# A change to a kernel

A Trainium2 kernel in raw Bass. Each change is traced through the code before it is run; then its result is given, and at the end why.

## The inputs

From the reference program:

~~~python
kernel_name = 'mk_flamingo_gated_d1_seqx_r2_0164e8'
~~~

The reference program's inputs, by name, type and shape:

~~~text
x: float32 [4, 2048, 512]
ctx_768: float32 [4, 77, 384]
g_xattn: float32 [1]
g_ffn: float32 [1]
L0_xattn_Wq: float32 [512, 1024]
L0_xattn_Wk: float32 [384, 1024]
L0_xattn_Wv: float32 [384, 1024]
L0_xattn_Wo: float32 [1024, 512]
L0_xattn_bo: float32 [512]
L0_ffn_W: float32 [8, 512, 512]
L0_ffn_b: float32 [8, 512]
L0_ffn_logits: float32 [8]
L0_ffn_u: float32 [8]
~~~

## The kernel

This version passes the check below. Parts that the changes do not touch are left out, as marked.

~~~python
from contextlib import ExitStack
import concourse.bass as bass
from concourse import mybir
ALU = mybir.AluOpType
ACT = mybir.ActivationFunctionType
AX = mybir.AxisListType
F32 = mybir.dt.float32
F16 = mybir.dt.float16
U32 = mybir.dt.uint32
P = 128
HEADS = 16
DH = 64
# ... lines 13 to 15 left out
PROB_BITS = 14
WF_BITS = 13
FLOOR = 1e-15
def flamingo_layer(nc, x, ctx_in, g_xattn, g_ffn, wq, wk, wv, wo, bo, ffn_w, ffn_b, logits, u, out):
    B, SQ, D = x.shape
    _, J, CD = ctx_in.shape
    ID = HEADS * DH
    HJ = HEADS * J
    NOPS = ffn_w.shape[0]
    KT = D // P
    CT = CD // P
    HP = ID // P
    BJ = B * J
    NQ = SQ // P
    NC = -(-HJ // P)
    PW = 2 * J
    BODY = (NC - 1) * P
    TAIL = HJ - BODY
    TH = TAIL // 2
# ... lines 35 to 39 left out
    BANKS = [(h, min(h + HB, HEADS)) for h in range(0, HEADS, HB)]
# ... lines 41 to 44 left out
    with ExitStack() as stack:
        def sb(name, shape, dt=F32):
            return stack.enter_context(nc.sbuf_tensor(name, shape, dt))
        def sem(name):
            return stack.enter_context(nc.semaphore(name))
        class Carve:
            def __init__(self, base):
                self.base, self.at = base, 0
            def take(self, words):
                self.at += words
                return self.base[:, self.at - words:self.at]
        A_WORDS = B * HJ
        SLOT_WORDS = B * KEYS // 2
# ... lines 58 to 62 left out
        wo_raw = fold_area[:, (KT - 1) * SLOT_WORDS:(KT - 1) * SLOT_WORDS + HP * D].rearrange("p (h n) -> p h n", h=HP)
# ... lines 64 to 67 left out
        bias = c.take(2 * D).rearrange("p (k n) -> p k n", k=2)
# ... lines 69 to 71 left out
        wf_again = last_slot[:, 2 * D:6 * D].rearrange("p (k n) -> p k n", k=KT)
# ... lines 73 to 75 left out
        slots = [slot(t) for t in range(KT)]
        vw_area = sb("vw_area", [P, KT * SLOT_WORDS])
        vw = vw_area[:, :].bitcast(F16).rearrange("p (t b c n) -> p t b c n", t=KT, b=B, n=P)
        c = Carve(vw_area)
        wv_raw = c.take(CT * ID).rearrange("p (k n) -> p k n", k=CT)
        ctx_raw = c.take(B * CD)[0:J, :].rearrange("p (b n) -> p b n", b=B)
        assert c.at <= SLOT_WORDS
        c.at = SLOT_WORDS
        wf_raw = c.take(KT * D).rearrange("p (k n) -> p k n", k=KT)
        c.at = 2 * SLOT_WORDS
        wk_raw = c.take(CT * ID).rearrange("p (k n) -> p k n", k=CT)
        ctxT = c.take(CT * BJ).rearrange("p (k n) -> p k n", k=CT)
        assert c.at <= 3 * SLOT_WORDS
        c.at = 3 * SLOT_WORDS
        wq_raw = c.take(KT * ID).rearrange("p (k n) -> p k n", k=KT)
        assert c.at <= 4 * SLOT_WORDS
        early = sb("early", [P, 8 * D])
        c = Carve(early)
        xs = c.take(D).bitcast(F16).rearrange("p (s n) -> p s n", s=2)
        xin = c.take(4 * D).rearrange("p (r n) -> p r n", r=4)
        xT = c.take(2 * D).bitcast(F16).rearrange("p (r s k n) -> p r s k n", r=2, s=2, k=KT)
        xn = c.take(D)
        c.at = 3 * D
        vT = c.take(HP * BJ).rearrange("p (h n) -> p h n", h=HP)
        assert c.at <= 8 * D
        c.at = 3 * D
        k_stage = c.take(2 * BJ).rearrange("p (e n) -> p e n", e=2)
        assert c.at <= 5 * D
        late = sb("late", [P, HP * D + HP * BJ])
        c = Carve(late)
        kT = c.take(HP * BJ).rearrange("p (h n) -> p h n", h=HP)
        wqT = c.take(HP * D).rearrange("p (h n) -> p h n", h=HP)
        c.at -= 4 * BJ
        v_stage = c.take(4 * BJ).rearrange("p (r e n) -> p r e n", r=2, e=2)
        c = Carve(late)
        x2s = c.take(D).bitcast(F16).rearrange("p (s n) -> p s n", s=2)
        probs = c.take(HJ)
        ps = c.take(KEYS // 2).bitcast(F16)
        pT = c.take(KEYS // 2).bitcast(F16).rearrange("p (c n) -> p c n", n=P)
        wf_split = c.take(KT * D).bitcast(F16).rearrange("p (s k n) -> p s k n", s=2, k=KT)
        assert c.at <= HP * D + HP * BJ
        pT_last = fold_area[:, 0:KEYS // 2].bitcast(F16).rearrange("p (c n) -> p c n", n=P)
        ident = sb("ident", [P, P])
        pick_area = sb("pick_area", [P, 88])
        pick, pick_idx = pick_area[0:1, 0:80], pick_area[0:1, 80:88].bitcast(U32)
# ... lines 121 to 123 left out
        VV, WO, KK, WQ, WF = range(5)
# ... lines 125 to 127 left out
        scale_v, scale_q, scale_f, back_o = red[:, 40:41], red[:, 41:42], red[:, 42:43], red[:, 43:44]
# ... lines 129 to 133 left out
        gates, gate_in = cst[:, 4:6], cst[:, 6:8]
# ... lines 135 to 139 left out
        banks = stack.enter_context(nc.psum_tensor("banks", [P, 8, 512], F32))
        s_ps = [banks[:, 0:3, :], banks[:, 5:8, :]]
        o_ps, f_ps = banks[:, 3, :], banks[:, 4, :]
        ctx_loaded, wf_loaded, small_loaded, gates_loaded, bias_loaded, wf_reloaded = (
            sem("ctx_loaded"), sem("wf_loaded"), sem("small_loaded"), sem("gates_loaded"), sem("bias_loaded"), sem("wf_reloaded"))
        wv_loaded, wo_loaded, wq_loaded, wk_loaded = ([sem(f"{w}_loaded{n}") for n in range(2)] for w in ("wv", "wo", "wq", "wk"))
        ident_zero, ident_ready, floor_set, consts_set, pads_set = (
            sem("ident_zero"), sem("ident_ready"), sem("floor_set"), sem("consts_set"), sem("pads_set"))
        ctxT_done, ctxT_copied = sem("ctxT_done"), sem("ctxT_copied")
        v_done, v_copied, v_scaled, v_scaled_end = sem("v_done"), sem("v_copied"), sem("v_scaled"), sem("v_scaled_end")
        k_done, k_copied = sem("k_done"), sem("k_copied")
# ... lines 151 to 157 stand in the diff
        v_staged, v_stage_hi, v_stage_lo = sem("v_staged"), sem("v_stage_hi"), sem("v_stage_lo")
        k_staged, k_stage_hi, k_stage_lo = sem("k_staged"), sem("k_stage_hi"), sem("k_stage_lo")
        vw_turned = [sem(f"vw_turned{t}") for t in range(KT)]
        pick_step, idx_ready, gate_ready = sem("pick_step"), sem("idx_ready"), sem("gate_ready")
        exp_scale_ready, o_scale_ready, f_scale_ready, bias_ready = (
            sem("exp_scale_ready"), sem("o_scale_ready"), sem("f_scale_ready"), sem("bias_ready"))
        x_loaded = [sem(f"x_loaded{r}") for r in range(B)]
        turn_due = sem("turn_due")
        out_stored = [sem(f"out_stored{r}") for r in range(2)]
        x_stats, x_var, ve1_ready, x_rstd, xn_ready, res_ready = (
            sem("x_stats"), sem("x_var"), sem("ve1_ready"), sem("x_rstd"), sem("xn_ready"), sem("res_ready"))
# ... lines 169 to 180 left out
        def valid(q):
            return not isinstance(q, int) or 0 <= q < NQ
        def nth(q, b, per=1):
            return q * (B * per) + b * per
        def positive(q, b, back):
            return not isinstance(q, int) or q * B + b - back >= 0
        def is_last(q, b):
            return isinstance(q, int) and q * B + b == NT - 1
        def is_first(q, b):
            return isinstance(q, int) and (q, b) == (0, 0)
# ... lines 191 to 202 left out
        def steps(eng, step):
            for n in range(FIRST):
                step(*tile(0, 0, n))
            with eng.Fori(FIRST // B, FIRST // B + LOOPS) as q:
                for n in range(B):
                    step(*tile(q, FIRST % B, n))
            for n in range(FIRST + LOOPS * B, NT + 3):
# ... lines 210 to 220 stand in the diff
        def staged(u):
# ... lines 222 to 227 stand in the diff
            return highs_after(u) + (u + 1) // HP * (LOWS - 1)
        def pair_banks(first):
            return banks[:, first:first + 2, 0:BJ].rearrange("p e (b j) -> p e b j", b=B)
        def pair_of_stage(stage):
            return stage.rearrange("p e (b j) -> p e b j", b=B)
        def pair_of_heads(cols):
            return cols.rearrange("p b (e j) -> p e b j", e=2)
        def one_bank(first, e, start, stop):
            return banks[:, first + e, 0:BJ].rearrange("p (b j) -> p b j", b=B)[:, :, start:stop]
        LAST_LOWS = [(0, 0, BODY - (HP - 1) * PW, LOW), (0, BODY - (HP - 1) * PW, J, TAIL),
                     (1, 0, BODY + TH - (HJ - J), TAIL), (1, BODY + TH - (HJ - J), J, LOW + TAIL - TH)]
        def low(lo, value, scale, hi):
            return nc.vector.scalar_tensor_tensor(out=lo, in0=value, scalar=scale, in1=hi, op0=ALU.mult, op1=ALU.subtract)
        @block.sync
        def _(sp):
            sp.dma_start(ctx_raw, ctx_in.rearrange("b j d -> j b d")).then_inc(ctx_loaded, 16)
            sp.dma_start(pick[0:1, 0:NOPS], logits.rearrange("(a n) -> a n", a=1)).then_inc(small_loaded, 16)
            sp.dma_start(pick[0:1, 8:8 + NOPS], u.rearrange("(a n) -> a n", a=1)).then_inc(small_loaded, 16)
            for n in range(2):
                cols = slice(n * ID // 2, (n + 1) * ID // 2)
                sp.dma_start(wv_raw[:, :, cols], wv.rearrange("(k p) n -> p k n", p=P)[:, :, cols]).then_inc(wv_loaded[n], 16)
# ... lines 249 to 260 stand in the diff
            for r in range(2):
                sp.dma_start(xin[:, r, :], x[r, 0:P, :]).then_inc(x_loaded[r], 16)
            def due(semaphore, count):
                sp.wait_ge(semaphore, count)
                sp.sem_inc(turn_due, 1)
            def turn_x(q1, b1):
                due(x_lo, nth(q1, b1) + 1)
                if positive(q1, b1, 2):
                    due(s_done, nth(q1, b1, len(BANKS)) - len(BANKS))
# ... lines 270 to 279 stand in the diff
                sp.wait_ge(vwT_tail, t + 1)
                sp.wait_ge(vwT_lo, lows_after((t + 1) * HP - 1))
                sp.wait_ge(v_stage_lo, staged_before((t + 1) * HP))
                if t == 0:
                    sp.wait_ge(v_done, HP)
                    sp.wait_ge(ctxT_done, B)
                if t == 1:
                    sp.wait_ge(parts_ready[WF], 1)
                if t == 2:
                    sp.wait_ge(k_done, HP)
                if t == 3:
                    sp.wait_ge(wqT_done, HP)
                    sp.wait_ge(parts_ready[WQ], 2)
                for b in range(B):
                    sp.dma_start_transpose(vw[:, t, b, :, :], slots[t][:, b, :]).then_inc(vw_turned[t], 16)
            turn_values(0)
            turn_values(1)
            sp.wait_ge(vwT_done, 2 * UNITS)
            turn_x(0, 0)
# ... lines 299 to 309 stand in the diff
                q3, b3 = tile(q, b, -3)
                ql, bl = tile(q, b, 3)
                def store():
                    sp.wait_ge(out_ready, nth(q3, b3) + 1)
                    sp.dma_start(out[b3, bass.ds(q3 * P, P), :], outb[:, b3 % 2, :]).then_inc(out_stored[b3 % 2], 16)
                if valid(q3) and valid(q):
                    store()
                if valid(q2):
                    if positive(q2, b2, 1) and not is_last(q2, b2):
# ... lines 319 to 322 left out
                                           x2s.rearrange("p s n -> p (s n)")).then_inc(x2T_turned, 16)
                if valid(q3) and not valid(q):
# ... lines 325 to 333 stand in the diff
                    turned = probs_place(q, b)
                    if not positive(q, b, 1):
# ... lines 336 to 338 left out
                    for piece in early:
                        for s, half_ready in enumerate((p_hi, p_lo)):
# ... lines 341 to 344 left out
                    if early:
                        sp.dma_start_transpose(turned[:, EARLY:NC, :], ps[:, EARLY * P:LOW]).then_inc(pT_parts[2], 16)
# ... lines 347 to 354 stand in the diff
        @block.gpsimd
        def _(pool):
            nc.gpsimd.memset(ident[:, :], 0.0).then_inc(ident_zero, 1)
            pool.wait_ge(ident_zero, 1)
            nc.gpsimd.affine_select(out=ident[:, :], in_=ident[:, :], compare_op=ALU.not_equal, fill=1.0, base=0,
                                    pattern=[[-1, P]], channel_multiplier=1).then_inc(ident_ready, 1)
            pool.dma_start(gate_in[:, 0:1], g_xattn.rearrange("(a n) -> a n", a=1).to_broadcast([P, 1])).then_inc(gates_loaded, 16)
            pool.dma_start(gate_in[:, 1:2], g_ffn.rearrange("(a n) -> a n", a=1).to_broadcast([P, 1])).then_inc(gates_loaded, 16)
# ... lines 363 to 366 left out
            def x_scale(q1, b1):
                pool.wait_ge(x_var, nth(q1, b1) + 1)
                nc.gpsimd.tensor_tensor(ve1, mv1[:, 1:2], eps, ALU.add).then_inc(ve1_ready, 1)
                pool.wait_ge(ve1_ready, nth(q1, b1) + 1)
                nc.gpsimd.tensor_tensor(rstd1, ve1, neg_half, ALU.pow).then_inc(x_rstd, 1)
            def residual(q1, b1):
                if positive(q1, b1, 4):
                    pool.wait_ge(out_ready, nth(q1, b1) - 3)
                nc.gpsimd.tensor_tensor(res[:, b1, :], xin[:, b1, :], bias[:, 0, :], ALU.add).then_inc(res_ready, 1)
            for t in range(KT):
                nc.gpsimd.memset(slots[t].rearrange("p b (s n) -> p (b s) n", s=2)[:, :, BODY + TAIL + TH:LOW], 0.0).then_inc(pads_set, 1)
            def staged_value(n):
                t, h = divmod((n + 1) * STAGED_EACH - 1, HP)
                value = pair_of_stage(v_stage[:, n % 2, :, :])
                hi, lo = (pair_of_heads(slots[t][:, :, at + h * PW:at + (h + 1) * PW]) for at in (0, LOW))
                pool.wait_ge(v_staged, n + 1)
                nc.gpsimd.tensor_copy(hi, value).then_inc(v_stage_hi, 1)
                pool.wait_ge(v_stage_hi, n + 1)
                nc.gpsimd.tensor_tensor(lo, value, hi, ALU.subtract).then_inc(v_stage_lo, 1)
            def staged_key(n):
                turn, h = divmod((n + 1) * STAGED_EACH - 1, HP)
                k = K_ORDER[turn]
                value = pair_of_stage(k_stage)
                hi, lo = (pair_of_heads(a_split[k][:, s, :, h * PW:(h + 1) * PW]) for s in range(2))
                if k < KT - 1:
                    pool.wait_ge(vw_turned[k], 16 * B)
                pool.wait_ge(k_staged, n + 1)
                nc.gpsimd.tensor_copy(hi, value).then_inc(k_stage_hi, 1)
                pool.wait_ge(k_stage_hi, n + 1)
# ... lines 396 to 427 stand in the diff
                first, second, third = (isinstance(q, int) and q * B + b == n for n in range(3))
                if valid(q2):
                    pool.wait_ge(x2_var, nth(q2, b2) + 1)
                    nc.gpsimd.tensor_tensor(ve2, mv2[:, 1:2], eps, ALU.add).then_inc(ve2_ready, 1)
                    pool.wait_ge(ve2_ready, nth(q2, b2) + 1)
                    nc.gpsimd.tensor_tensor(rstd2, ve2, neg_half, ALU.pow).then_inc(x2_rstd, 1)
# ... lines 434 to 443 stand in the diff
                if valid(q1) and not first and not second:
                    residual(q1, b1)
                if valid(q2):
                    pool.wait_ge(x2n_ready, nth(q2, b2) + 1)
                    nc.gpsimd.tensor_tensor(res[:, b2, :], res[:, b2, :], bias[:, 1, :], ALU.add).then_inc(x2b_ready, 1)
            steps(pool, step)
        @block.scalar
        def _(act):
# ... lines 452 to 464 left out
            nc.scalar.activation(gates, gate_in, ACT.Tanh).then_inc(gate_ready, 1)
            def x_high(q1, b1):
                act.wait_ge(xn_ready, nth(q1, b1) + 1)
                if positive(q1, b1, 1):
                    act.wait_ge(xT_turned, nth(q1, b1, 16))
                nc.scalar.activation(xs[:, 0, :], xn, ACT.Copy, scale=2.0 ** XN_BITS).then_inc(x_hi, 1)
            for h in range(0, HP, 2):
                act.wait_ge(v_done, h + 2)
                nc.scalar.copy(vT[:, h:h + 2, :], banks[:, h:h + 2, 0:BJ]).then_inc(v_copied, 1)
# ... lines 474 to 479 stand in the diff
            copy_k(0)
            def value_high(t, h):
                u = t * HP + h
                act.wait_ge(vwT_done, 2 * (u + 1))
                if staged(u):
# ... lines 485 to 506 stand in the diff
                for h in range(HP):
                    v = turn * HP + h
                    act.wait_ge(a_done, 2 * (v + 1))
                    if staged(v):
                        n = staged_before(v)
                        if n:
                            act.wait_ge(k_stage_lo, n)
# ... lines 514 to 523 stand in the diff
                q2, b2 = tile(q, b, -2)
                if valid(q2):
                    act.wait_ge(x2n_ready, nth(q2, b2) + 1)
                    if positive(q2, b2, 1):
                        act.wait_ge(x2T_turned, nth(q2, b2, 16))
                    nc.scalar.activation(x2s[:, 0, :], x2n, ACT.Copy, scale=2.0 ** XN_BITS).then_inc(x2_hi, 1)
                first = is_first(q, b)
                if valid(q):
                    exponentials(q, b, 0)
                if valid(q1) and not first:
                    x_high(q1, b1)
                if valid(q):
# ... lines 536 to 538 left out
                    for piece in pieces(q, b):
                        probs_high(q, b, piece)
# ... lines 541 to 547 stand in the diff
            def exponentials(q, b, k):
                cols = slice(BANKS[k][0] * J, BANKS[k][1] * J)
                act.wait_ge(shifted, nth(q, b, NB) + k + 1)
                nc.scalar.activation(probs[:, cols], probs[:, cols], ACT.Exp, scale=exp_scale).then_inc(exp_done, 1)
            def probs_high(q, b, piece):
                h0, h1 = heads_of(piece)
                act.wait_ge(p_ready, pieces_done(q, b, piece))
                if piece[0] == 0 and positive(q, b, 1):
# ... lines 556 to 561 left out
                nc.scalar.activation(ps[:, h0 * J:h1 * J], probs[:, h0 * J:h1 * J], ACT.Copy,
                                     scale=2.0 ** PROB_BITS).then_inc(p_hi, 1)
            steps(act, step)
        @block.vector
        def _(dve):
# ... lines 567 to 579 left out
            def part(m, n, data):
                return nc.vector.tensor_reduce(part_of(m, n), data, AX.XY, ALU.max, apply_absolute_value=True).then_inc(parts_ready[m], 1)
            def largest(m):
                dve.wait_ge(parts_ready[m], PARTS[m])
                nc.vector.reduce_max(amax[:, m:m + 1], parts_of(m), AX.X).then_inc(amax_ready[m], 1)
# ... lines 585 to 592 left out
            def x_moments(q1, b1):
                dve.wait_ge(x_loaded[b1], nth(q1, 0, 4) + 16)
                nc.vector.bn_stats(bn1, xin[:, b1, :]).then_inc(x_stats, 1)
            def x_variance():
                nc.vector.bn_aggr(mv1, bn1).then_inc(x_var, 1)
            def x_normalized(q1, b1):
                dve.wait_ge(x_rstd, nth(q1, b1) + 1)
                nc.vector.tensor_scalar(xn, xin[:, b1, :], mv1[:, 0:1], rstd1, ALU.subtract, ALU.mult).then_inc(xn_ready, 1)
# ... lines 601 to 606 left out
            def key_part(n):
                dve.wait_ge(k_copied, n + 1)
                part(KK, n, kT[:, 2 * n:2 * n + 2, :])
            dve.wait_ge(floor_set, 1)
            value_part(0)
            for n in range(2):
                dve.wait_ge(wo_loaded[n], 16)
                part(WO, n, wo_raw[:, n * HP // 2:(n + 1) * HP // 2, :])
# ... lines 615 to 620 stand in the diff
            power_of_two(VV, 4)
            dve.wait_ge(pow_step[WO], 3)
            dve.wait_ge(pow_step[VV], 3)
            nc.vector.scalar_tensor_tensor(out=scale_v, in0=rcp[:, VV:VV + 1], scalar=2.0 ** FOLD_BITS, in1=rcp[:, WO:WO + 1],
                                           op0=ALU.mult, op1=ALU.mult).then_inc(scale_v_ready, 1)
            dve.wait_ge(scale_v_ready, 1)
            for h0, h1 in ((0, 2), (2, 5)):
                nc.vector.tensor_scalar(vT[:, h0:h1, :], vT[:, h0:h1, :], scale_v, None, ALU.mult).then_inc(v_scaled, 1)
            def value_low(t, h):
# ... lines 630 to 636 stand in the diff
                    nc.vector.tensor_tensor(pair_of_heads(slots[t][:, :, LOW + h * PW:LOW + (h + 1) * PW]), pair_banks(first),
                                            pair_of_heads(slots[t][:, :, cols]), ALU.subtract).then_inc(vwT_lo, 1)
                else:
                    for e, start, stop, beyond in LAST_LOWS:
                        key = (HEADS - 2 + e) * J
                        nc.vector.tensor_tensor(slots[t][:, :, key + beyond + start:key + beyond + stop], one_bank(first, e, start, stop),
                                                slots[t][:, :, key + start:key + stop], ALU.subtract).then_inc(vwT_lo, 1)
# ... lines 644 to 664 stand in the diff
                        dve.wait_ge(pow_step[WQ], 3)
# ... lines 666 to 679 stand in the diff
                for h in range(HP):
                    v = turn * HP + h
                    cols = slice(h * PW, (h + 1) * PW)
                    if not staged(v):
# ... lines 684 to 706 stand in the diff
                                           in1=pow2[:, WQ:WQ + 1], op0=ALU.mult, op1=ALU.mult).then_inc(exp_scale_ready, 1)
            nc.vector.scalar_tensor_tensor(out=back_o, in0=pow2[:, VV:VV + 1], scalar=back * 2.0 ** -PROB_BITS,
                                           in1=pow2[:, WO:WO + 1], op0=ALU.mult, op1=ALU.mult).then_inc(o_scale_ready, 1)
            dve.wait_ge(gate_ready, 1)
            nc.vector.scalar_tensor_tensor(out=f_scale, in0=pow2[:, WF:WF + 1], scalar=2.0 ** (-WF_BITS - XN_BITS),
                                           in1=gates[:, 1:2], op0=ALU.mult, op1=ALU.mult).then_inc(f_scale_ready, 1)
            dve.wait_ge(o_scale_ready, 1)
            nc.vector.tensor_tensor(o_scale, back_o, gates[:, 0:1], ALU.mult).then_inc(o_scale_ready, 1)
# ... lines 715 to 717 left out
            def step(q, b):
# ... lines 719 to 722 left out
                def maxima(k):
                    h0, h1 = BANKS[k]
                    dve.wait_ge(s_done, nth(q, b, NB) + k + 1)
                    nc.vector.reduce_max(mx[:, h0:h1], by_head(s_ps[b % 2][:, k, 0:(h1 - h0) * J]), AX.X).then_inc(mx_ready, 1)
                def shift(k):
                    h0, h1 = BANKS[k]
# ... lines 729 to 731 left out
                def softmax(piece):
                    h0, h1 = heads_of(piece)
# ... lines 734 to 742 left out
                def probs_low(piece):
                    h0, h1 = heads_of(piece)
# ... lines 745 to 815 left out
        def _(pe):
            def split_products(ps, lhs, rhs, first, last):
                for n, (l, r) in enumerate(((0, 0), (0, 1), (1, 0))):
                    mm = nc.tensor.matmul(ps, lhs(l), rhs(r), start=first and n == 0, stop=last and n == 2)
# ... lines 820 to 822 left out
            for b in range(B):
                for k in range(CT):
                    mm = nc.tensor.transpose(banks[:, b, k * J:(k + 1) * J], ctx_raw[:, b, k * P:(k + 1) * P], ident[0:J, 0:J])
                mm.then_inc(ctxT_done, 1)
            pe.wait_ge(ctxT_copied, B)
            for h in range(HP):
                if h % (HP // 2) == 0:
                    pe.wait_ge(wv_loaded[h // (HP // 2)], 16)
                for k in range(CT):
                    mm = nc.tensor.matmul(banks[:, h, 0:BJ], wv_raw[:, k, h * P:(h + 1) * P], ctxT[:, k, :],
# ... lines 833 to 837 left out
            def keys_of(h):
                if h % (HP // 2) == 0:
                    pe.wait_ge(wk_loaded[h // (HP // 2)], 16)
                if h == 2:
                    pe.wait_ge(v_copied, HP // 2)
                if h >= 4 and h % 2 == 0:
                    pe.wait_ge(k_copied, h // 2)
                for k in range(CT):
                    mm = nc.tensor.matmul(banks[:, k_bank(h), 0:BJ], wk_raw[:, k, h * P:(h + 1) * P], ctxT[:, k, :],
                                          start=k == 0, stop=k == CT - 1)
                mm.then_inc(k_done, 1)
            pe.wait_ge(v_copied, 2)
            spread(WO, 0)
            pe.wait_ge(parts_ready[VV], 2)
# ... lines 852 to 866 stand in the diff
                else:
                    pe.wait_ge(a_lo, highs_after(v))
            def unit(first, weights, data, t, h, done):
                for e in range(2):
                    rows = slice(DH * e, DH * e + DH)
                    nc.tensor.matmul(banks[:, first + e, 0:BJ], weights[rows, h, t * P:(t + 1) * P], data[rows, h, :],
                                     start=True, stop=True).then_inc(done, 1)
# ... lines 874 to 881 stand in the diff
                    if u == 1:
                        pe.wait_ge(pow_step[WO], 1)
                    if u == 2:
                        pe.wait_ge(v_scaled, 2)
# ... lines 886 to 921 stand in the diff
                pe.wait_ge(a_lo, highs_after(UNITS - 1))
                pe.wait_ge(k_stage_lo, staged_before(UNITS))
            def scores(q, b):
                pe.wait_ge(xT_turned, nth(q, b, 16) + 16)
                for n, (h0, h1) in enumerate(BANKS):
                    if positive(q, b, 2):
# ... lines 928 to 930 left out
                    for k in range(KT):
                        mm = split_products(s_ps[b % 2][:, n, 0:(h1 - h0) * J], lambda s: xT[:, b % 2, s, k, :],
                                            lambda s: a_split[k][:, s, b, h0 * J:h1 * J], k == 0, k == KT - 1)
                    mm.then_inc(s_done, 1)
            def attention(q, b):
                *early, last = pieces(q, b)
                turned = probs_place(q, b)
                turns = 16 if not positive(q, b, 1) else 32
# ... lines 939 to 949 left out
                for ch in range(NC - 1):
                    if early and ch == EARLY:
                        pe.wait_ge(pT_parts[2], turns)
                        pe.wait_ge(pT_turned, nth(q, b, 16) + 16)
                    split_products(o_ps, lambda s: turned[:, s * NC + ch, :], lambda s: vw[:, :, b, s * NC + ch, :], ch == 0, False)
                for ch in (NC - 1, 2 * NC - 1):
                    mm = nc.tensor.matmul(o_ps, turned[0:TAIL + TH, ch, :], vw[0:TAIL + TH, :, b, ch, :],
                                          start=False, stop=ch == 2 * NC - 1)
                mm.then_inc(o_done, 1)
            def ffn(q, b):
                pe.wait_ge(x2T_turned, nth(q, b, 16) + 16)
# ... lines 961 to 967 stand in the diff
                for k in range(KT):
                    mm = split_products(f_ps, lambda s: turned[:, s, k, :], lambda s: wf_split[:, s, k, :], k == 0, k == KT - 1)
                mm.then_inc(f_done, 1)
            def step(q, b):
                qp, bp = tile(q, b, -1)
                q2, b2 = tile(q, b, -2)
                if valid(q):
# ... lines 975 to 982 left out
def kernel(**inputs):
# ... lines 984 to 989 left out
    for name in _INS:
        a = np.ascontiguousarray(inputs[name])
        arrays[f"in_{name}"] = a
        args.append(nc.dram_tensor(f"in_{name}", a.shape, mb.dt.from_np(a.dtype), kind="ExternalInput").ap())
    shape = inputs["x"].shape
    args.append(nc.dram_tensor("out_0", shape, mb.dt.float32, kind="ExternalOutput").ap())
# ... lines 996 to 998 left out
~~~

## The check

Each version is built for the chip and then run in the instruction-level simulator with its race detector on. The run must end, and the outputs must be finite and agree with the reference within bounds. A version can fail by a data race, a semaphore race, a deadlock, NaN or inf, wrong values, a read of memory that it has not written, or a refusal by the build. The simulator fills memory that was never written with NaN and refuses most reads of bytes that still belong to an earlier tile.

## Change 1, to the kernel above

~~~diff
--- before.py
+++ after.py
@@ -151,7 +151,7 @@
         parts_ready, amax_ready, amax_spread, pow_step = (
             [sem(f"{w}{m}") for m in range(5)] for w in ("parts_ready", "amax_ready", "amax_spread", "pow_step"))
         scale_v_ready, scale_q_ready, scale_f_ready = sem("scale_v_ready"), sem("scale_q_ready"), sem("scale_f_ready")
-        wqT_done, wqT_even, wqT_odd = sem("wqT_done"), sem("wqT_even"), sem("wqT_odd")
+        wqT_done, wqT_copied, k_scaled = sem("wqT_done"), sem("wqT_copied"), sem("k_scaled")
         wf_scaled, wf_hi, wf_lo = sem("wf_scaled"), sem("wf_hi"), sem("wf_lo")
         a_done, a_hi, a_lo = sem("a_done"), sem("a_hi"), sem("a_lo")
         vwT_done, vwT_hi, vwT_tail, vwT_lo = sem("vwT_done"), sem("vwT_hi"), sem("vwT_tail"), sem("vwT_lo")
@@ -210,11 +210,11 @@
                 step(*tile(0, 0, n))
         UNITS = KT * HP
         V_BANKS = [0, 4, 2]
-        A_BANKS = [6, 2, 0, 4]
-        WQ_BANKS = [6, 7, 2, 3, 0, 1, 4, 5]
+        A_BANKS = [6, 0, 4, 2]
         LOWS = 4
         STAGED_EACH = 5
-        K_AFTER = [(1, 1), (1, 6), (2, 3)]
+        Q_AFTER = [9, 14, 19, 23]
+        K_AFTER = Q_AFTER[:3]
         K_ORDER = [*range(KT - 2), KT - 1, KT - 2]
         def k_bank(h):
             return 2 + h if h < 2 else 6 + h % 2
@@ -222,6 +222,10 @@
             return u % STAGED_EACH == STAGED_EACH - 1
         def staged_before(u):
             return u // STAGED_EACH
+        def value_bank(u):
+            return V_BANKS[(u + sum(u > w for w in Q_AFTER)) % 3]
+        def query_bank(n):
+            return V_BANKS[(Q_AFTER[n] + 1 + n) % 3]
         def highs_after(u):
             return u + 1 - staged_before(u + 1)
         def lows_after(u):
@@ -249,12 +253,12 @@
             for n in range(2):
                 rows = slice(n * HP // 2, (n + 1) * HP // 2)
                 sp.dma_start(wo_raw[:, rows, :], wo.rearrange("(h p) n -> p h n", p=P)[:, rows, :]).then_inc(wo_loaded[n], 16)
+            sp.wait_ge(idx_ready, 1)
+            op = sp.value_load(pick_idx[0:1, 0:1], min_val=0, max_val=NOPS - 1)
+            sp.dma_start(wf_raw, ffn_w[bass.ds(op, 1), :, :].rearrange("o (k p) n -> p (o k) n", p=P)).then_inc(wf_loaded, 16)
             for n in range(2):
                 cols = slice(n * ID // 2, (n + 1) * ID // 2)
                 sp.dma_start(wk_raw[:, :, cols], wk.rearrange("(k p) n -> p k n", p=P)[:, :, cols]).then_inc(wk_loaded[n], 16)
-            sp.wait_ge(idx_ready, 1)
-            op = sp.value_load(pick_idx[0:1, 0:1], min_val=0, max_val=NOPS - 1)
-            sp.dma_start(wf_raw, ffn_w[bass.ds(op, 1), :, :].rearrange("o (k p) n -> p (o k) n", p=P)).then_inc(wf_loaded, 16)
             for n in range(2):
                 rows = slice(n * KT // 2, (n + 1) * KT // 2)
                 sp.dma_start(wq_raw[:, rows, :], wq.rearrange("(k p) n -> p k n", p=P)[:, rows, :]).then_inc(wq_loaded[n], 16)
@@ -270,10 +274,7 @@
                 sp.dma_start_transpose(xT[:, b1 % 2].rearrange("p s k n -> p (s k) n"),
                                        xs.rearrange("p s n -> p (s n)")).then_inc(xT_turned, 16)
             def load_x(ql, bl):
-                if positive(ql, bl, 4):
-                    sp.wait_ge(res_ready, nth(ql, bl) - 3)
-                else:
-                    sp.wait_ge(k_stage_lo, staged_before(UNITS))
+                sp.wait_ge(res_ready, nth(ql, bl) - 3)
                 sp.dma_start(xin[:, bl, :], x[bl, bass.ds(ql * P, P), :]).then_inc(x_loaded[bl], 16)
             def turn_values(t):
                 sp.wait_ge(pads_set, KT)
@@ -299,11 +300,10 @@
             turn_values(2)
             turn_x(0, 1)
             turn_values(3)
-            def load_late():
-                sp.wait_ge(vw_turned[KT - 1], 16 * B)
-                sp.dma_start(bias[:, 0, :], bo.rearrange("(a n) -> a n", a=1).to_broadcast([P, D])).then_inc(bias_loaded, 16)
-                sp.dma_start(bias[:, 1, :], ffn_b[bass.ds(op, 1), :].to_broadcast([P, D])).then_inc(bias_loaded, 16)
-                sp.dma_start(wf_again, ffn_w[bass.ds(op, 1), :, :].rearrange("o (k p) n -> p (o k) n", p=P)).then_inc(wf_reloaded, 16)
+            sp.wait_ge(vw_turned[KT - 1], 16 * B)
+            sp.dma_start(bias[:, 0, :], bo.rearrange("(a n) -> a n", a=1).to_broadcast([P, D])).then_inc(bias_loaded, 16)
+            sp.dma_start(bias[:, 1, :], ffn_b[bass.ds(op, 1), :].to_broadcast([P, D])).then_inc(bias_loaded, 16)
+            sp.dma_start(wf_again, ffn_w[bass.ds(op, 1), :, :].rearrange("o (k p) n -> p (o k) n", p=P)).then_inc(wf_reloaded, 16)
             def step(q, b):
                 q1, b1 = tile(q, b, 1)
                 q2, b2 = tile(q, b, -2)
@@ -325,9 +325,7 @@
                     store()
                 if valid(q1) and not is_first(q, b):
                     turn_x(q1, b1)
-                if isinstance(q, int) and (q, b) == (0, 0):
-                    load_x(0, 2)
-                if valid(ql):
+                if valid(ql) and positive(ql, bl, 4):
                     load_x(ql, bl)
                 if valid(q):
                     *early, last = pieces(q, b)
@@ -347,8 +345,6 @@
                     due(p_lo, pieces_done(q, b, last))
                     start = NC + EARLY if early else 0
                     sp.dma_start_transpose(turned[:, start:, :], ps[:, start * P:]).then_inc(pT_turned, 16)
-                if is_first(q, b):
-                    load_late()
             steps(sp, step)
             for r in range(2):
                 sp.wait_ge(out_stored[r], 16 * (NT // 2))
@@ -396,32 +392,18 @@
                 nc.gpsimd.tensor_tensor(lo, value, hi, ALU.subtract).then_inc(k_stage_lo, 1)
             for n in range(staged_before(UNITS)):
                 staged_value(n)
-            staged_key(0)
-            x_scale(0, 0)
-            staged_key(1)
-            staged_key(2)
+                if n == 3:
+                    x_scale(0, 0)
             x_scale(0, 1)
-            for n in range(3, staged_before(UNITS)):
+            for n in range(staged_before(UNITS)):
                 staged_key(n)
             pool.wait_ge(a_done, 2 * UNITS)
             nc.gpsimd.memset(ps.rearrange("p (s n) -> p s n", s=2)[:, :, BODY + TAIL + TH:LOW], 0.0).then_inc(pad_zeroed, 1)
-            wf_flat = wf_again.rearrange("p k n -> p (k n)")
-            def biases():
-                pool.wait_ge(bias_loaded, 32)
-                pool.wait_ge(gate_ready, 1)
-                for k in range(2):
-                    nc.gpsimd.tensor_tensor(bias[:, k, :], bias[:, k, :], gates[:, k:k + 1].to_broadcast([P, D]), ALU.mult).then_inc(bias_ready, 1)
-                pool.wait_ge(bias_ready, 2)
-            def weights_scaled():
-                pool.wait_ge(wf_reloaded, 16)
-                pool.wait_ge(scale_f_ready, 1)
-                nc.gpsimd.tensor_tensor(wf_flat, wf_flat, scale_f.to_broadcast([P, KT * D]), ALU.mult).then_inc(wf_scaled, 1)
             def weights_low():
-                pool.wait_ge(wf_scaled, 1)
                 pool.wait_ge(wf_hi, 1)
-                nc.gpsimd.tensor_tensor(wf_split[:, 1, :, :].rearrange("p k n -> p (k n)"), wf_flat,
-                                        wf_split[:, 0, :, :].rearrange("p k n -> p (k n)"), ALU.subtract).then_inc(wf_lo, 1)
-                pool.wait_ge(wf_lo, 1)
+                for k in range(KT):
+                    nc.gpsimd.tensor_tensor(wf_split[:, 1, k, :], wf_again[:, k, :], wf_split[:, 0, k, :], ALU.subtract).then_inc(wf_lo, 1)
+                pool.wait_ge(wf_lo, KT)
             def step(q, b):
                 q1, b1 = tile(q, b, 1)
                 q2, b2 = tile(q, b, -2)
@@ -434,10 +416,9 @@
                 if valid(q1) and not first:
                     x_scale(q1, b1)
                 if second:
-                    biases()
+                    pool.wait_ge(bias_ready, 2)
                     residual(0, 0)
                     residual(0, 1)
-                    weights_scaled()
                 if third:
                     weights_low()
                     residual(0, 2)
@@ -474,6 +455,11 @@
             def copy_k(h):
                 act.wait_ge(k_done, h + 2)
                 nc.scalar.copy(kT[:, h:h + 2, :], banks[:, k_bank(h):k_bank(h) + 2, 0:BJ]).then_inc(k_copied, 1)
+            def copy_q(n):
+                act.wait_ge(wqT_done, 2 * n + 2)
+                if n == 3:
+                    act.wait_ge(v_stage_lo, staged_before(UNITS))
+                nc.scalar.copy(wqT[:, 2 * n:2 * n + 2, :], banks[:, query_bank(n):query_bank(n) + 2, :]).then_inc(wqT_copied, 1)
             act.wait_ge(scale_v_ready, 1)
             act.wait_ge(v_copied, HP // 2)
             nc.scalar.activation(vT[:, 5:HP, :], vT[:, 5:HP, :], ACT.Copy, scale=scale_v).then_inc(v_scaled_end, 1)
@@ -485,22 +471,19 @@
                     n = staged_before(u)
                     if n >= 2:
                         act.wait_ge(v_stage_lo, n - 1)
-                    nc.scalar.copy(v_stage[:, n % 2, :, :], banks[:, V_BANKS[u % 3]:V_BANKS[u % 3] + 2, 0:BJ]).then_inc(v_staged, 1)
+                    nc.scalar.copy(v_stage[:, n % 2, :, :], banks[:, value_bank(u):value_bank(u) + 2, 0:BJ]).then_inc(v_staged, 1)
                 else:
-                    nc.scalar.copy(pair_of_heads(slots[t][:, :, h * PW:(h + 1) * PW]), pair_banks(V_BANKS[u % 3])).then_inc(vwT_hi, 1)
+                    nc.scalar.copy(pair_of_heads(slots[t][:, :, h * PW:(h + 1) * PW]), pair_banks(value_bank(u))).then_inc(vwT_hi, 1)
             for t in range(KT):
                 for h in range(HP):
                     value_high(t, h)
-                    if (t, h) in K_AFTER:
-                        copy_k(2 * K_AFTER.index((t, h)) + 2)
+                    u = t * HP + h
+                    if u in Q_AFTER:
+                        copy_q(Q_AFTER.index(u))
+                    if u in K_AFTER:
+                        copy_k(2 * K_AFTER.index(u) + 2)
                 act.wait_ge(vwT_hi, highs_after((t + 1) * HP - 1))
                 nc.scalar.copy(slots[t][:, :, LOW + BODY:LOW + BODY + TAIL], slots[t][:, :, BODY:HJ]).then_inc(vwT_tail, 1)
-            act.wait_ge(scale_q_ready, 1)
-            for h in range(0, HP, 2):
-                act.wait_ge(wqT_done, h + 1)
-                if h == 6:
-                    act.wait_ge(v_stage_lo, staged_before(UNITS))
-                nc.scalar.activation(wqT[:, h, :], banks[:, WQ_BANKS[h], :], ACT.Copy, scale=scale_q).then_inc(wqT_even, 1)
             for turn, k in enumerate(K_ORDER):
                 if k < KT - 1:
                     act.wait_ge(vw_turned[k], 16 * B)
@@ -514,10 +497,13 @@
                         nc.scalar.copy(k_stage, banks[:, A_BANKS[v % 4]:A_BANKS[v % 4] + 2, 0:BJ]).then_inc(k_staged, 1)
                     else:
                         nc.scalar.copy(pair_of_heads(a_split[k][:, 0, :, h * PW:(h + 1) * PW]), pair_banks(A_BANKS[v % 4])).then_inc(a_hi, 1)
-                    if v == 5:
+                    if v == 1:
                         x_high(0, 0)
-                    if v == 14:
+                    if v == 12:
                         x_high(0, 1)
+            act.wait_ge(k_stage_lo, staged_before(UNITS))
+            for r in range(2, B):
+                act.dma_start(xin[:, r, :], x[r, 0:P, :]).then_inc(x_loaded[r], 16)
             act.wait_ge(exp_scale_ready, 1)
             def step(q, b):
                 q1, b1 = tile(q, b, 1)
@@ -541,7 +527,15 @@
                     act.wait_ge(p_hi, pieces_done(q, b, last))
                     nc.scalar.copy(ps.rearrange("p (s n) -> p s n", s=2)[:, :, HJ:HJ + TH],
                                    ps[:, BODY:HJ].rearrange("p (s n) -> p s n", s=2)).then_inc(p_tail, 1)
+                if first:
+                    act.wait_ge(bias_loaded, 32)
+                    act.wait_ge(gate_ready, 1)
+                    for k in range(2):
+                        nc.scalar.activation(bias[:, k, :], bias[:, k, :], ACT.Copy, scale=gates[:, k:k + 1]).then_inc(bias_ready, 1)
                 if isinstance(q, int) and (q, b) == (0, 1):
+                    act.wait_ge(wf_reloaded, 16)
+                    act.wait_ge(scale_f_ready, 1)
+                    nc.scalar.activation(wf_again, wf_again, ACT.Copy, scale=scale_f).then_inc(wf_scaled, 1)
                     act.wait_ge(wf_scaled, 1)
                     nc.scalar.copy(wf_split[:, 0, :, :], wf_again).then_inc(wf_hi, 1)
             NB = len(BANKS)
@@ -615,6 +609,9 @@
             largest(WO)
             value_part(1)
             value_part(2)
+            dve.wait_ge(wf_loaded, 16)
+            part(WF, 0, wf_raw)
+            largest(WF)
             value_part(3)
             largest(VV)
             power_of_two(WO, 0)
@@ -630,7 +627,7 @@
                 u = t * HP + h
                 if staged(u):
                     return
-                first = V_BANKS[u % 3]
+                first = value_bank(u)
                 dve.wait_ge(vwT_hi, highs_after(u))
                 if h < HP - 1:
                     cols = slice(h * PW, (h + 1) * PW)
@@ -644,21 +641,22 @@
             for t in range(KT):
                 for h in range(HP):
                     value_low(t, h)
-                    if (t, h) == K_AFTER[0]:
-                        dve.wait_ge(wf_loaded, 16)
-                        part(WF, 0, wf_raw)
-                        largest(WF)
-                        key_part(0)
-                    if (t, h) in K_AFTER[1:]:
-                        n = K_AFTER.index((t, h)) - 1
+                    u = t * HP + h
+                    if u in K_AFTER[:2]:
+                        n = K_AFTER.index(u)
                         dve.wait_ge(wq_loaded[n], 16)
                         part(WQ, n, wq_raw[:, n * KT // 2:(n + 1) * KT // 2, :])
-                        key_part(n + 1)
-                    if (t, h) == (KT - 2, HP - 1):
-                        key_part(HP // 2 - 1)
+                        key_part(n)
+                    if u == K_AFTER[2]:
                         largest(WQ)
+                        key_part(2)
+                        x_moments(0, 0)
+                        dve.wait_ge(x_stats, 1)
+                        x_variance()
+                    if u == K_AFTER[2] + 2:
+                        key_part(3)
                         largest(KK)
-                    if (t, h) == (KT - 1, 3):
+                    if u == Q_AFTER[3] + 1:
                         power_of_two(KK, 6)
                         power_of_two(WQ, 7)
                         dve.wait_ge(pow_step[KK], 3)
@@ -666,14 +664,13 @@
                         nc.vector.scalar_tensor_tensor(out=scale_q, in0=rcp[:, KK:KK + 1], scalar=2.0 ** FOLD_BITS, in1=rcp[:, WQ:WQ + 1],
                                                        op0=ALU.mult, op1=ALU.mult).then_inc(scale_q_ready, 1)
                         dve.wait_ge(scale_q_ready, 1)
+                    if u in (Q_AFTER[3] + 2, Q_AFTER[3] + 4):
+                        h0 = 0 if u == Q_AFTER[3] + 2 else HP // 2
+                        nc.vector.tensor_scalar(kT[:, h0:h0 + HP // 2, :], kT[:, h0:h0 + HP // 2, :], scale_q, None, ALU.mult).then_inc(k_scaled, 1)
+                    if u == Q_AFTER[3] + 6:
                         power_of_two(WF, 6, P)
                         dve.wait_ge(pow_step[WF], 3)
                         nc.vector.tensor_scalar(scale_f, rcp[:, WF:WF + 1], 2.0 ** WF_BITS, None, ALU.mult).then_inc(scale_f_ready, 1)
-            for h in range(1, HP, 2):
-                dve.wait_ge(wqT_done, h + 1)
-                if h == 5:
-                    dve.wait_ge(v_stage_lo, staged_before(UNITS))
-                nc.vector.tensor_scalar(wqT[:, h, :], banks[:, WQ_BANKS[h], :], scale_q, None, ALU.mult).then_inc(wqT_odd, 1)
             for turn, k in enumerate(K_ORDER):
                 if k < KT - 1:
                     dve.wait_ge(vw_turned[k], 16 * B)
@@ -684,23 +681,17 @@
                         dve.wait_ge(a_hi, highs_after(v))
                         nc.vector.tensor_tensor(pair_of_heads(a_split[k][:, 1, :, cols]), pair_banks(A_BANKS[v % 4]),
                                                 pair_of_heads(a_split[k][:, 0, :, cols]), ALU.subtract).then_inc(a_lo, 1)
-                    if v == 1:
-                        x_moments(0, 0)
+                    if v == 0:
+                        x_normalized(0, 0)
                     if v == 2:
-                        dve.wait_ge(x_stats, 1)
-                        x_variance()
-                    if v == 4:
-                        x_normalized(0, 0)
-                    if v == 6:
                         x_low(0, 0)
-                    if v == 8:
                         x_moments(0, 1)
-                    if v == 9:
+                    if v == 3:
                         dve.wait_ge(x_stats, 2)
                         x_variance()
-                    if v == 12:
+                    if v == 6:
                         x_normalized(0, 1)
-                    if v == 16:
+                    if v == 14:
                         x_low(0, 1)
             back = 2.0 ** -FOLD_BITS
             nc.vector.scalar_tensor_tensor(out=exp_scale, in0=pow2[:, KK:KK + 1], scalar=back * 2.0 ** -XN_BITS * DH ** -0.5,
@@ -852,15 +843,26 @@
             keys_of(0)
             spread(VV, 4)
             keys_of(1)
-            def query_turned(h):
-                for k in range(KT):
-                    mm = nc.tensor.transpose(banks[:, WQ_BANKS[h], k * P:(k + 1) * P], wq_raw[:, k, h * P:(h + 1) * P], ident[:, :])
-                mm.then_inc(wqT_done, 1)
+            def query_turned(n):
+                if n == 0:
+                    for half in range(2):
+                        pe.wait_ge(wq_loaded[half], 16)
+                for h in (2 * n, 2 * n + 1):
+                    for k in range(KT):
+                        mm = nc.tensor.transpose(banks[:, query_bank(n) + h % 2, k * P:(k + 1) * P],
+                                                 wq_raw[:, k, h * P:(h + 1) * P], ident[:, :])
+                    mm.then_inc(wqT_done, 1)
             def value_bank_free(u):
                 if staged(u):
                     pe.wait_ge(v_staged, staged_before(u) + 1)
                 else:
                     pe.wait_ge(vwT_lo, lows_after(u))
+            def before_free(place):
+                turns = [w + 1 + n for n, w in enumerate(Q_AFTER)]
+                if place in turns:
+                    pe.wait_ge(wqT_copied, turns.index(place) + 1)
+                else:
+                    value_bank_free(place - sum(turn < place for turn in turns))
             def key_bank_free(v):
                 if staged(v):
                     pe.wait_ge(k_staged, staged_before(v) + 1)
@@ -874,8 +876,9 @@
             for t in range(KT):
                 for h in range(HP):
                     u = t * HP + h
-                    if u >= 3:
-                        value_bank_free(u - 3)
+                    place = u + sum(u > w for w in Q_AFTER)
+                    if place >= 3:
+                        before_free(place - 3)
                     if u == 0:
                         pe.wait_ge(v_scaled, 1)
                         pe.wait_ge(pow_step[VV], 1)
@@ -886,36 +889,31 @@
                         pe.wait_ge(k_copied, 1)
                     if u == 5:
                         pe.wait_ge(v_scaled_end, 1)
-                    unit(V_BANKS[u % 3], wo_raw, vT, t, h, vwT_done)
-                    if (t, h) in K_AFTER:
-                        hk = 2 * K_AFTER.index((t, h)) + 2
-                        keys_of(hk)
-                        keys_of(hk + 1)
-                    if t == KT - 1:
-                        if h == 3:
+                    unit(value_bank(u), wo_raw, vT, t, h, vwT_done)
+                    if u in Q_AFTER:
+                        n = Q_AFTER.index(u)
+                        before_free(place - 2)
+                        query_turned(n)
+                        if u in K_AFTER:
+                            keys_of(2 * n + 2)
+                            keys_of(2 * n + 3)
+                        else:
                             pe.wait_ge(k_copied, HP // 2)
                             spread(WF, 6, P)
                             spread(KK, 6)
                             spread(WQ, 7)
-                        if h == 5:
-                            pe.wait_ge(pow_step[KK], 1)
-                            pe.wait_ge(pow_step[WF], 1)
-                            for n in range(2):
-                                pe.wait_ge(wq_loaded[n], 16)
-                            query_turned(0)
-                        if h == 6:
-                            pe.wait_ge(pow_step[WQ], 1)
-                            query_turned(1)
-            for h in range(2, HP):
-                value_bank_free(UNITS - 4 + h // 2)
-                query_turned(h)
+            pe.wait_ge(pow_step[KK], 1)
+            pe.wait_ge(pow_step[WQ], 1)
+            pe.wait_ge(pow_step[WF], 1)
+            pe.wait_ge(wqT_copied, HP // 2)
             for turn, k in enumerate(K_ORDER):
                 for h in range(HP):
                     v = turn * HP + h
-                    if v < 4:
-                        pe.wait_ge(wqT_even, v + 1)
-                        pe.wait_ge(wqT_odd, v + 1)
-                    else:
+                    if v in (0, HP // 2):
+                        pe.wait_ge(k_scaled, 1 + v // (HP // 2))
+                    if 0 < v < 4:
+                        value_bank_free(UNITS - 4 + v)
+                    if v >= 4:
                         key_bank_free(v - 4)
                     unit(A_BANKS[v % 4], wqT, kT, k, h, a_done)
             def keys_folded():
@@ -961,7 +959,7 @@
                 if positive(q, b, 1):
                     pe.wait_ge(out_ready, nth(q, b))
                 else:
-                    pe.wait_ge(wf_lo, 1)
+                    pe.wait_ge(wf_lo, KT)
                 turned = x2_place(q, b)
                 if is_last(*tile(q, b, 1)):
                     pe.wait_ge(x2_rstd, nth(q, b) + 2)
~~~

### Trace

1. Hunks in order.
- Semaphores: `wqT_even`/`wqT_odd` become `wqT_copied`, and `k_scaled` is new.
- Bank order: `A_BANKS` becomes [6, 0, 4, 2], `WQ_BANKS` goes, `Q_AFTER = [9, 14, 19, 23]`, `K_AFTER = Q_AFTER[:3]`. New helpers are `value_bank` and `query_bank`.
- SP: the `wf_raw` load moves before `wk`, `load_x` loses a branch, and the late loads are inlined.
- Pool: order of `x_scale`; bias and wf scaling leave; `wf_lo` counts to KT.
- ACT: `copy_q` is interleaved in the value loop, `xin` rows 2 and up are loaded by ACT, and bias and wf scaling arrive.
- DVE: parts and powers move, `kT` is scaled by `scale_q`, and the x steps move.
- PE: `query_turned(n)` turns two heads inside the value loop, `before_free` is added, and the waits of the key fold change.

2. Sizes. HP = 16*64/128 = 8. A bank of 512 words is copied whole into a `wqT` row of D words, so D = 512 and KT = 4. UNITS = 32. `STAGED_EACH = 5` makes the staged units 4, 9, 14, 19, 24, 29, and `staged_before(32)` = 6.

3. Do the rotating banks still alternate correctly? Queries take places 10, 16, 22, 27, which give banks 4, 4, 4, 0. Unit 9 has place 9, its query waits on place 7 (unit 7), and 7%3 = 10%3 = 1. Unit 10 at place 11 waits on unit 8. Unit 12 at place 13 waits on `wqT_copied` 1. Middle trip: unit 17 at place 19 waits on place 16, `wqT_copied` 2. Last: query 3 at place 27 waits on place 24 (unit 21); unit 26 at place 30 waits on place 27, `wqT_copied` 4. Reuse of the pairs is guarded.

4. Key banks 6 and 7: `keys_of(2)` and `keys_of(3)` at unit 9, and later pairs wait `k_copied` 2 and 3. At unit 23 PE waits `k_copied` 4, and ACT copies pairs at start, 9, 14 and 19, which is four. The spreads then use banks 6 and 7. Before the fold PE waits `pow_step` of KK, WQ and WF. This closes for the printed lines.

5. DVE order. `key_part(0)` at unit 9 needs `k_copied` 1; at 14 it needs 2, which ACT gives after 9; at 19 it needs 3, given after 14; at 21 it needs 4, given after 19. No cycle lies here. `largest(WQ)` has both parts from units 9 and 14.

6. `copy_q` on ACT. The lines are `act.wait_ge(wqT_done, 2 * n + 2)`, then `if n == 3: act.wait_ge(v_stage_lo, staged_before(UNITS))`. The count asked for is 6. It stands inside the value loop, at u = 23, where before it stood after that loop. Can the count reach 6 there?
- `v_stage_lo` is incremented only in Pool's `staged_value(n)`, once each, after `pool.wait_ge(v_staged, n + 1)`.
- `v_staged` is incremented only by ACT in `value_high` for staged units. By u = 23 ACT has handled 4, 9, 14 and 19, so `v_staged` is at most 4.
- Pool completes n = 0..3, so `v_stage_lo` stops at 4. `staged_value(4)` needs `v_staged` 5.
- That fifth increment comes from `value_high` at u = 24, behind the waiting `copy_q(3)` on the same ACT stream.
The cycle ACT wait, Pool wait, ACT later instruction is closed. No other printed line increments either semaphore.

7. Does anything else free ACT? PE reaches query 3 and increments `wqT_done` to 8, so the first wait passes and the second does not. PE goes on to unit 26, which needs `wqT_copied` 4 and stops. DVE stops at a low of unit 25 at the latest, since `vwT_hi` for it comes from ACT after 23. SP waits in `turn_values(3)` for `v_stage_lo` 6. The hang takes no particular timing.

8. Why the wait exists: `c.at -= 4 * BJ` lays `v_stage` over the last 4*BJ words of `wqT`. Does `copy_q(2)`, with heads 4 and 5 up to word 3072 of `wqT`, touch it too? The stage begins at word 4096 - 4*BJ. J above 64 is suggested by three score banks per tile; with B = 4 that gives BJ above 256 and a start below 3072, inside head 5. The deleted DVE loop had its stage wait at `h == 5`, in line with that. ACT before `copy_q(2)` at u = 19 has waited only for `v_stage_lo` 2 (n = 3 asks n - 1), so Pool's reads of stage slot 0 for n = 2 are not ordered against that write. This is a possible data race before u = 23. In time Pool has five units to finish that slot.

9. Rest of the fold. `k_scaled` 1 and 2 come from DVE at units 25 and 27, and PE waits them at v = 0 and 8. Banks 0, 4, 2 for v = 1, 2, 3 wait on units 29, 30, 31: places 33, 34, 35 give V_BANKS 0, 4, 2, so they match. `k_stage` sits in `early`, where `vT` also lies; its users come after the value phase. `xin` rows 2 and 3 are loaded by ACT after `k_stage_lo` 6, which keeps the old guard.

10. Tail work. Bias scaling on ACT waits `bias_loaded` 32 and `gate_ready`, and Pool waits `bias_ready` 2. wf scaling waits `wf_reloaded` and `scale_f_ready`, then `wf_scaled` 1 before the cast. Pool's four lows count `wf_lo` to 4, which PE asks for. A [P,1] scale is a legal ACT operand per the Trainium skill's ScalarE page. These steps close but are never reached.

11. Weighing. The ACT wait for `v_stage_lo` 6 at u = 23 cannot be met on any schedule. The overlap of `copy_q(2)` with stage slot 0 is a second fault that a race detector could name earlier, but it rests on J. The forecast is a deadlock, with a data race as the nearest alternative.

Verdict before the run: it deadlocks (chance of passing: 2 in 100).

### Result

The version failed with a data race.

~~~text
RaceCondition: Single-core race (core 0)
WRITE(late) without proper synchronization with prior op READ(late) which is Pool instruction #22, but this WRITE is only synchronized with Pool instructions through #20.
Prior Instruction I-587 :  PL TensorTensor wait:S[v_stage_hi]>=3 out=[dt.float16@fold_area_set+12444:[[40576, 128], [77, 2], [2560, 4], [1, 77]]] in=[dt.float32@late_set+5328:[[6560, 128], [1, 616]], dt.float16@fold_area_set+11164:[[40576, 128], [77, 2], [2560, 4], [1, 77]]] op=AluOpType.subtract  update:S[v_stage_lo]++1
Current Instruction I-947 : ACT TensorCopy wait:S[wqT_done]>=6 out=[dt.float32@late_set+4512:[[6560, 128], [1, 1024]]] in=[dt.float32@banks_set+2048:[[4096, 128], [1, 1024]]]  update:S[wqT_copied]++1
~~~

## Trying a fix

Step 8's overlap: late width 6560 gives BJ = 308, so copy_q(2), I-947, writes words 4512-5535 over stage slot 0 at 5328, which Pool's I-587 reads. Staged units 24 and 29 follow, so waits cannot serve; one slot moves behind wq_raw, removing step 6's wait too.

~~~diff
--- before.py
+++ after.py
@@ -89,4 +89,5 @@
         c.at = 3 * SLOT_WORDS
         wq_raw = c.take(KT * ID).rearrange("p (k n) -> p k n", k=KT)
+        v_stage = c.take(2 * BJ).rearrange("p (e n) -> p e n", e=2)
         assert c.at <= 4 * SLOT_WORDS
         early = sb("early", [P, 8 * D])
@@ -106,6 +107,4 @@
         kT = c.take(HP * BJ).rearrange("p (h n) -> p h n", h=HP)
         wqT = c.take(HP * D).rearrange("p (h n) -> p h n", h=HP)
-        c.at -= 4 * BJ
-        v_stage = c.take(4 * BJ).rearrange("p (r e n) -> p r e n", r=2, e=2)
         c = Carve(late)
         x2s = c.take(D).bitcast(F16).rearrange("p (s n) -> p s n", s=2)
@@ -374,5 +373,5 @@
             def staged_value(n):
                 t, h = divmod((n + 1) * STAGED_EACH - 1, HP)
-                value = pair_of_stage(v_stage[:, n % 2, :, :])
+                value = pair_of_stage(v_stage)
                 hi, lo = (pair_of_heads(slots[t][:, :, at + h * PW:at + (h + 1) * PW]) for at in (0, LOW))
                 pool.wait_ge(v_staged, n + 1)
@@ -458,6 +457,4 @@
             def copy_q(n):
                 act.wait_ge(wqT_done, 2 * n + 2)
-                if n == 3:
-                    act.wait_ge(v_stage_lo, staged_before(UNITS))
                 nc.scalar.copy(wqT[:, 2 * n:2 * n + 2, :], banks[:, query_bank(n):query_bank(n) + 2, :]).then_inc(wqT_copied, 1)
             act.wait_ge(scale_v_ready, 1)
@@ -470,7 +467,7 @@
                 if staged(u):
                     n = staged_before(u)
-                    if n >= 2:
-                        act.wait_ge(v_stage_lo, n - 1)
-                    nc.scalar.copy(v_stage[:, n % 2, :, :], banks[:, value_bank(u):value_bank(u) + 2, 0:BJ]).then_inc(v_staged, 1)
+                    if n:
+                        act.wait_ge(v_stage_lo, n)
+                    nc.scalar.copy(v_stage, banks[:, value_bank(u):value_bank(u) + 2, 0:BJ]).then_inc(v_staged, 1)
                 else:
                     nc.scalar.copy(pair_of_heads(slots[t][:, :, h * PW:(h + 1) * PW]), pair_banks(value_bank(u))).then_inc(vwT_hi, 1)
~~~

The 616 stage words fit the 1024 left behind wq_raw, and turn_values(3) already waits for v_stage_lo 6 before writing there. ACT waits for count n before refilling the single slot; Pool reaches it from v_staged n and, before its fifth value, x_var from DVE's unit 19. No cycle follows. The left-out lines and a second fault hidden by the first remain the risk. Chance of passing: 84 in 100.

The patched version passed the check.

The run confirms that the patched version passes; it was not run on a chip. It cures the fault: the stage shares no word with `wqT`. Given up is double buffering: ACT waits for Pool's previous staged value, not the one before it. The query copies stay interleaved. "Waits cannot serve" holds for their present place; queries 2 and 3 could instead be turned and copied after Pool's last stage read, losing that interleaving (not run). Dropping the `n == 3` wait was not tested alone.

## Why change 1 failed

The rule comes from the message: a write needs an ordering with every earlier read of the same words. Before the change the query copies came after the value loop, and the waits for all the stage reads stood ahead of the first heads that overlap the scratch. The change moved the copies between the staged units, where ahead of `copy_q(2)` only an older stage read is waited for.

A chip is exposed too: the engines are ordered only by semaphores (Trainium skill, architecture page), so a late Pool read would take `wqT` words and spoil a low half. That needs Pool to lag by five units (not run). The `copy_q(3)` wait would hang it on every schedule (not run).

The trace in hindsight. Step 8 had the reported pair, and step 11 then ranked it second because it "rests on J". The printed code points to the overlap without J: the deleted loops waited for the stage at `h == 5` on DVE and at `h == 6` on ACT but not at head 4, which suggests that the stage begins in head 5, which `copy_q(2)` writes. Step 8 also let Pool's five units of slack soften the finding. The checker reports missing order, and `copy_q(2)` precedes the deadlocked `copy_q(3)` on ACT, so the race is met first.

The deadlock of step 6 is real in the code but was not reached in the failing run; the patched version drops the wait and does not have it. Step 7 places SP wrongly: before `turn_values(2)` and `turn_values(3)` SP waits for `vwT_done` 64, which PE, stopped at unit 26, never gives. Step 9 misplaces a wait: with HP = 8, `if v in (0, HP // 2)` makes PE wait for `k_scaled` 1 and 2 at v = 0 and 4, not at 0 and 8.

Step 8 also missed a further effect: were ACT to get there, the stage write at unit 24 would overwrite 208 words of the finished head 5 and 408 of head 6, and the one at unit 29 the rest of head 6 and all of head 7. Moving `v_stage` removes that too.

To carry over. When copies into a buffer move earlier than the last use of a scratch area laid over part of it, compare each copy's word range with the scratch, and place the resulting races and unreachable waits in stream order: of two on one engine, the one at the earlier instruction is met first.
